# A change to a kernel

A Trainium2 kernel in Tile for eight cores. Each change is traced through the code before it is run; then its result is given, and at the end why.

## The inputs

From the reference program:

~~~python
kernel_name = 'mk_prb_d1_jaxref_r4_564115'
~~~

The reference program's inputs, by name, type and shape, before any split over the cores:

~~~text
L0_attn_x: bfloat16 [8, 1024, 256]
L0_attn_Wq: bfloat16 [256, 256]
L0_attn_bq: bfloat16 [256]
L0_attn_Wk: bfloat16 [256, 256]
L0_attn_bk: bfloat16 [256]
L0_attn_Wv: bfloat16 [256, 256]
L0_attn_bv: bfloat16 [256]
L0_attn_Wo: bfloat16 [256, 256]
L0_attn_bo: bfloat16 [256]
L0_attn_g1: bfloat16 [256]
L0_attn_b1: bfloat16 [256]
L0_attn_W1: bfloat16 [256, 1024]
L0_attn_c1: bfloat16 [1024]
L0_attn_W2: bfloat16 [1024, 256]
L0_attn_c2: bfloat16 [256]
L0_attn_g2: bfloat16 [256]
L0_attn_b2: bfloat16 [256]
L0_ffn_gate_w: bfloat16 [8, 256]
L0_ffn_expert_w: bfloat16 [8, 256, 256]
~~~

## The kernel

This version passes the check below.

~~~python
import ml_dtypes
import numpy as np
from concourse import bass, mybir
from concourse.libnrt import (
    PhysicalAddress,
    get_dma_mask_from_physical,
    logical_to_physical_core_id,
)
BF = mybir.dt.bfloat16
F32 = mybir.dt.float32
I32 = mybir.dt.int32
U32 = mybir.dt.uint32
ALU = mybir.AluOpType
ACTF = mybir.ActivationFunctionType
AX = mybir.AxisListType
S, D, H, HD, FFN, E, NT = 1024, 256, 16, 16, 1024, 8, 8
WIN = 160
PAD = 64
EPS = 1e-5
RANGE = 60
PRO = (64, 0)
def input_shard_spec():
    return {"L0_attn_x": (("core_a", "core_b", "hbm"), None, None)}
def _tables(nc):
    p = np.arange(128)[:, None]
    c = np.arange(32)[None, :]
    first = np.zeros((128, 128), np.float32)
    first[0] = 1.0
    tab = np.concatenate(
        [
            np.eye(128),
            c >= p % 32,
            c <= p % 32,
            first,
            np.broadcast_to(E - np.arange(E), (128, E)),
            (p % 64) // 16 == np.arange(4)[None, :],
            p < np.arange(128)[None, :],
            np.ones((128, 128)),
            np.broadcast_to(128 * np.arange(8), (128, 8)),
            np.broadcast_to(128 * np.tril(np.ones((8, 8)), -1).reshape(-1), (128, 64)),
            np.broadcast_to(np.arange(16), (128, 16)),
        ],
        axis=1,
    )
    return nc.inline_tensor(tab.astype(ml_dtypes.bfloat16), name="tab")
def _band(nc):
    d = np.arange(640)[None, :] - 256 - np.arange(128)[:, None]
    return nc.inline_tensor(np.where(np.abs(d) <= 64, 0.0, -1e30).astype(ml_dtypes.bfloat16), name="band")
def kernel(tc, ins, outs):
    nc = tc.nc
    out = outs[0]
    x = ins["L0_attn_x"]
    V, A, P, PE, SP = nc.vector, nc.scalar, nc.gpsimd, nc.tensor, nc.sync
    from contextlib import ExitStack
    es = ExitStack()
    with es:
        cp = es.enter_context(tc.sbuf_pool(name="const", bufs=1))
        wk = es.enter_context(tc.sbuf_pool(name="work", bufs=3))
        ps_s = es.enter_context(tc.psum_pool(name="ps_s", bufs=2))
        ps_m = es.enter_context(tc.psum_pool(name="ps_m", bufs=2))
        ps_av = es.enter_context(tc.psum_pool(name="ps_av", bufs=2))
        ET = mybir.EngineType
        es_ms = ExitStack()
        es_ms.enter_context(tc.manual_schedule(engines={ET.Pool, ET.SP, ET.PE}))
        def ct(shape, dt, name):
            return cp.tile(shape, dt, name=name)
        def zero(eng, ap):
            eng.memset(ap.bitcast(F32), 0.0)
        xt = ct([128, NT, D], BF, "xt")
        xv = x[:, :, :].rearrange("o (t p) d -> p (o t) d", p=128)
        tab = ct([128, 676], BF, "tabb")
        A.dma_start(out=tab[:], in_=_tables(nc)[:, :])
        for c in range(4):
            SP.dma_start(out=xt[:, 2 * c : 2 * c + 2, :], in_=xv[:, 2 * c : 2 * c + 2, :])
        def load_w(name, kt, n, eng):
            t = ct([128, kt, n], BF, name)
            eng.dma_start(out=t[:], in_=ins[name][:, :].rearrange("(k p) n -> p k n", p=128))
            return t
        ident = tab[:, 0:128]
        tri = tab[:, 128:192].rearrange("p (a c) -> p a c", a=2)
        firstrow = tab[:, 192:320]
        etab = tab[:, 320:328]
        upper = tab[:, 332:460]
        ones = tab[:, 460:588]
        thr = tab[:, 588:596]
        below = tab[:, 596:660].rearrange("p (e f) -> p e f", f=E)
        slot = tab[:, 660:676]
        Wk = load_w("L0_attn_Wk", 2, D, A)
        Wq = load_w("L0_attn_Wq", 2, D, A)
        Wv = load_w("L0_attn_Wv", 2, D, SP)
        def load_pp(name, k):
            t = ct([128, k], BF, name + "_b")
            SP.dma_start(out=t[:], in_=ins[name][:].rearrange("(k p) -> p k", p=128))
            return t
        def load_bc(name):
            t = ct([128, D], BF, name + "_r")
            SP.dma_start(out=t[:], in_=ins[name][:].partition_broadcast(128))
            return t
        def load_row(name):
            t = ct([1, D], BF, name + "_r")
            SP.dma_start(out=t[:], in_=ins[name][:].unsqueeze(0))
            return t
        bqb = load_pp("L0_attn_bq", 2)
        Wo = load_w("L0_attn_Wo", 2, D, SP)
        bvb = load_pp("L0_attn_bv", 2)
        bo = load_row("L0_attn_bo")
        gw = ct([E, D], BF, "gw")
        SP.dma_start(out=gw[:], in_=ins["L0_ffn_gate_w"][:, :])
        ew = ct([128, E, 2, D], BF, "ew")
        ewv = ins["L0_ffn_expert_w"][:, :, :].rearrange("e (f p) h -> p e f h", p=128)
        for c in range(2):
            SP.dma_start(out=ew[:, 4 * c : 4 * c + 4], in_=ewv[:, 4 * c : 4 * c + 4])
        W1 = load_w("L0_attn_W1", 2, FFN, SP)
        b1b = load_pp("L0_attn_b1", 2)
        g1b = load_pp("L0_attn_g1", 2)
        c1b = load_pp("L0_attn_c1", 8)
        c2 = load_row("L0_attn_c2")
        b1r = load_row("L0_attn_b1")
        b2 = load_bc("L0_attn_b2")
        g2 = load_bc("L0_attn_g2")
        W2 = load_w("L0_attn_W2", 8, D, SP)
        kx = ct([128, 2, 2, 16, 4, 32], BF, "kx")
        vs = ct([128, 4, NT, 4, 17], BF, "vs")
        vbdf = [ct([128, 4352], BF, f"vbd{hf}") for hf in range(2)]
        vbd = [v[:].rearrange("p (i s t g d) -> p i s t g d", i=4, s=4, t=4, g=4) for v in vbdf]
        qT = ct([128, 2, S + 2 * PAD], BF, "qT")
        nhalf = ct([128, 8], F32, "nhalf")
        epst = ct([128, 1], F32, "epst")
        sel = ct([128, 4], F32, "sel")
        bq = ct([128, 2], F32, "bq")
        g1 = ct([128, 2], F32, "g1")
        c1 = ct([128, 8], F32, "c1")
        xn = ct([128, NT, D], BF, "xn")
        xnT = ct([128, 2, S], BF, "xnT")
        es_at = ExitStack()
        atp = es_at.enter_context(tc.sbuf_pool(name="attn", bufs=1))
        NPT = 4
        PT = [atp.tile([128, 2, 4, 576], BF, name=f"PT{i}") for i in range(NPT)]
        wz = ct([128, 512], BF, "wz")
        zero(V, wz[:])
        P.memset(epst[:], EPS)
        P.memset(nhalf[:], -0.5)
        dummy = ct([128, 4], F32, "dummy")
        A.activation(dummy[:, 0:1], epst[:], ACTF.Sqrt)
        zero(P, qT[:, :, 0:PAD])
        zero(P, qT[:, :, PAD + S :])
        zero(P, vbdf[0][:])
        P.memset(vs[:, :, :, :, 16:17], 1.0)
        P.tensor_copy(sel[:], tab[:, 328:332])
        zero(P, vbdf[1][:])
        P.tensor_copy(bq[:], bqb[:])
        for t in PT:
            zero(P, t[:, 0, :, 0:64])
            zero(P, t[:, 0, :, 224:352])
            zero(P, t[:, 1, :, 160:288])
            zero(P, t[:, 1, :, 448:512])
        P.tensor_copy(g1[:], g1b[:])
        P.tensor_copy(c1[:], c1b[:])
        cb1 = ct([128, D], BF, "cb1")
        zero(P, cb1[:])
        P.tensor_tensor(out=cb1[0:1, :], in0=c2[:], in1=b1r[:], op=ALU.add)
        NJ = 15
        xs = nc.dram_tensor("xs", [NJ * 128, D], BF)
        ys = nc.dram_tensor("ys", [NJ * 128, D], BF)
        SP.dma_start(out=xs[:, :].rearrange("(j p) d -> p j d", p=128),
                     in_=wz[:, 0:D].unsqueeze(1).to_broadcast([128, NJ, D]))
        wps = ps_av.tile([128, 512], F32, name="av")
        for n in range(26):
            PE.matmul(wps[:], lhsT=wz[:, 0:128], rhs=wz[:], start=True, stop=True)
        mv0 = [wk.tile([128, 2, 2], F32, name=f"mv0{c}") for c in range(4)]
        sds = {}
        def ln0_stats(c):
            for j in range(2):
                st = wk.tile([128, 6], F32, name="st0")
                V.bn_stats(out=st[:], in_=xt[:, 2 * c + j, :])
                V.bn_aggr(out=mv0[c][:, j, :], in_=st[:])
            sds[c] = wk.tile([128, 2], F32, name="sd")
            A.activation(sds[c][:], mv0[c][:, :, 1], ACTF.Sqrt, bias=epst[:])
            if c == 3:
                A.activation(dummy[:, 2:4], sds[c][:], ACTF.Exp, scale=-1.0)
        def ln0_apply(c):
            V.reciprocal(out=mv0[c][:, :, 1], in_=sds[c][:])
            tp = ps_m.tile([128, 2, 256], BF, name="mm")
            for j in range(2):
                t = 2 * c + j
                V.tensor_scalar(
                    out=xn[:, t, :], in0=xt[:, t, :], scalar1=mv0[c][:, j, 0:1], scalar2=mv0[c][:, j, 1:2],
                    op0=ALU.subtract, op1=ALU.mult,
                )
                for k in range(2):
                    PE.transpose(
                        tp[:, k, 128 * j : 128 * j + 128],
                        xn[:, t, 128 * k : 128 * k + 128], ident,
                    )
            A.copy(xnT[:, :, 256 * c : 256 * c + 256], tp[:])
        def proj(hf, pts=(0, 1)):
            cs = slice(512 * hf, 512 * hf + 512)
            for pt in pts:
                pk = ps_s.tile([128, 2, 512], F32, name="s")
                for w, W in enumerate((Wk, Wq)):
                    for k in range(2):
                        PE.matmul(pk[:, w], lhsT=W[:, k, 128 * pt : 128 * pt + 128],
                                  rhs=xnT[:, k, cs], start=k == 0, stop=k == 1)
                kT = wk.tile([128, 16, 32], BF, name="kT")
                A.copy(kT[:].rearrange("p b j -> p (b j)"), pk[:, 0])
                for i in range(4):
                    V.tensor_scalar_mul(kx[:, hf, pt, :, i, :], kT[:], sel[:, i : i + 1])
                qo = qT[:, pt, PAD + 512 * hf : PAD + 512 * hf + 512]
                A.activation(qo, pk[:, 1], ACTF.Identity, bias=bq[:, pt : pt + 1])
        def vproj(t):
            pv = ps_av.tile([128, 4, 4, 16], F32, name="av")
            for k in range(2):
                PE.matmul(pv[:], lhsT=xnT[:, k, 128 * t : 128 * t + 128],
                          rhs=Wv[:, k, :].rearrange("p (g i d) -> p i g d", g=4, i=4),
                          start=k == 0, stop=k == 1)
            if t % 2:
                A.copy(vs[:, :, t, :, 0:16], pv[:])
            else:
                V.tensor_copy(vs[:, :, t, :, 0:16], pv[:])
        vdram = [nc.dram_tensor(f"vdram{hf}", [128, 1088], BF) for hf in range(2)]
        def vspread(hf):
            ts = slice(4 * hf, 4 * hf + 4)
            SP.dma_start(out=vdram[hf].rearrange("p (i t n) -> p i t n", i=4, t=4),
                         in_=vs[:, :, ts].rearrange("p i t g d -> p i t (g d)"))
            for i in range(4):
                SP.dma_start(
                    out=vbd[hf][32 * i : 32 * i + 32, i].rearrange("j s t g d -> j s (t g d)"),
                    in_=vdram[hf].rearrange("(s j) (i n) -> j i s n", s=4, i=4)[:, i])
        gT = ct([128, 2, E], BF, "gT")
        oh = ct([128, NT + 1, E], BF, "oh")
        P.memset(oh[:, NT, :], 0.0)
        posi = ct([128, NT], U32, "posi")
        tei = ct([1, 16], I32, "tei")
        xsb = ct([128, NJ, D], BF, "xsb")
        def gate_transpose():
            gp = ps_m.tile([128, 2, E], BF, name="mm")
            for k in range(2):
                PE.transpose(gp[:, k, :], gw[:, 128 * k : 128 * k + 128], ident[0:E, 0:E])
            A.copy(gT[:], gp[:])
        def gate_scores():
            sc = ps_m.tile([128, NT, E], F32, name="mm")
            for t in range(NT):
                for k in range(2):
                    PE.matmul(sc[:, t, :], lhsT=xnT[:, k, 128 * t : 128 * t + 128], rhs=gT[:, k, :],
                              start=k == 0, stop=k == 1)
            scs = wk.tile([128, NT, E], F32, name="scs")
            V.tensor_copy(scs[:], sc[:])
            mx = wk.tile([128, NT], F32, name="mx")
            V.tensor_reduce(out=mx[:], in_=scs[:], axis=AX.X, op=ALU.max)
            eq = wk.tile([128, NT, E], F32, name="eq")
            eb = etab.unsqueeze(1).to_broadcast([128, NT, E])
            V.tensor_tensor(out=eq[:], in0=scs[:], in1=mx[:].unsqueeze(2).to_broadcast([128, NT, E]), op=ALU.is_ge)
            V.tensor_tensor(out=eq[:], in0=eq[:], in1=eb, op=ALU.mult)
            code = wk.tile([128, NT], F32, name="code")
            V.tensor_reduce(out=code[:], in_=eq[:], axis=AX.X, op=ALU.max)
            V.tensor_tensor(out=oh[:, 0:NT, :], in0=code[:].unsqueeze(2).to_broadcast([128, NT, E]), in1=eb, op=ALU.is_equal)
        def gate_sort():
            rk = ps_m.tile([128, NT + 1, E], F32, name="mm")
            PE.matmul(rk[:], lhsT=upper, rhs=oh[:], start=True, stop=False)
            for t in range(NT):
                PE.matmul(rk[:, t + 1 :, :], lhsT=ones, rhs=oh[:, t : t + 1, :].to_broadcast([128, NT - t, E]),
                          start=False, stop=t == NT - 1)
            rks = wk.tile([128, NT + 1, E], F32, name="rks")
            V.tensor_copy(rks[:], rk[:])
            w = wk.tile([128, 16, E], F32, name="gw0")
            tl = wk.tile([128, E], F32, name="tl")
            V.tensor_tensor(out=w[:, 0:E, :], in0=rks[:, NT, :].unsqueeze(2).to_broadcast([128, E, 8]),
                            in1=thr.unsqueeze(1).to_broadcast([128, E, 8]), op=ALU.is_gt)
            V.tensor_reduce(out=tl[:], in_=w[:, 0:E, :], axis=AX.X, op=ALU.add)
            bs = wk.tile([128, E], F32, name="bs")
            V.tensor_tensor(out=w[:, 0:E, :], in0=below, in1=tl[:].unsqueeze(1).to_broadcast([128, E, E]), op=ALU.mult)
            V.tensor_reduce(out=bs[:], in_=w[:, 0:E, :], axis=AX.X, op=ALU.add)
            po = wk.tile([128, NT, E], F32, name="po")
            V.tensor_tensor(out=po[:], in0=rks[:, 0:NT, :], in1=bs[:].unsqueeze(1).to_broadcast([128, NT, E]), op=ALU.add)
            V.tensor_tensor(out=po[:], in0=po[:], in1=oh[:, 0:NT, :], op=ALU.mult)
            pos = wk.tile([128, NT], F32, name="pos")
            V.tensor_reduce(out=pos[:], in_=po[:], axis=AX.X, op=ALU.add)
            V.tensor_copy(posi[:], pos[:])
            sent = []
            for t in range(NT):
                d = P.indirect_dma_start(
                    out=xs[:, :], out_offset=bass.IndirectOffsetOnAxis(ap=posi[:, t : t + 1], axis=0),
                    in_=xn[:, t, :], in_offset=None)
                for o in sent:
                    tc.declare_no_dep(d.ins, o.ins, reason="distinct rows")
                sent.append(d)
            en = wk.tile([1, E], F32, name="en")
            V.tensor_single_scalar(en[:], bs[0:1, :], 1.0 / 128.0, op=ALU.mult)
            V.tensor_tensor(out=en[:], in0=en[:], in1=tl[0:1, :], op=ALU.add)
            V.tensor_tensor(out=w[0:1], in0=slot[0:1, :].unsqueeze(2).to_broadcast([1, 16, E]),
                            in1=en[:].unsqueeze(1).to_broadcast([1, 16, E]), op=ALU.is_ge)
            te = wk.tile([1, 16], F32, name="te")
            V.tensor_reduce(out=te[:], in_=w[0:1], axis=AX.X, op=ALU.add)
            V.tensor_single_scalar(te[:], te[:], float(E - 1), op=ALU.min)
            V.tensor_copy(tei[:], te[:])
        def load_sorted():
            for h in range(2):
                js = slice(8 * h, min(8 * h + 8, NJ))
                SP.dma_start(out=xsb[:, js, :], in_=xs[:, :].rearrange("(j p) d -> p j d", p=128)[:, js])
        weT = ct([128, E, 2, D], BF, "weT")
        xnb = ct([128, NT, D], BF, "xnb")
        base = ct([128, NT, D], BF, "base")
        c1f = ct([128, 8], F32, "c1f")
        W1g = ct([128, 2, FFN], BF, "W1g")
        dg1 = ct([128, 2, 128], BF, "dg1")
        def fold_wo():
            ro = wk.tile([128, D], BF, name="ro")
            rp = ps_m.tile([128, D], F32, name="mm")
            for k in range(2):
                PE.matmul(rp[:], lhsT=bvb[:, k : k + 1].to_broadcast([128, 128]), rhs=Wo[:, k, :],
                          start=k == 0, stop=False)
            PE.matmul(rp[:], lhsT=firstrow[0:1, :], rhs=bo[:], start=False, stop=True)
            A.copy(ro[:], rp[:])
            V.tensor_tensor(out=xnb[:], in0=xn[:], in1=ro[:].unsqueeze(1).to_broadcast([128, NT, D]), op=ALU.add)
        def fold_w1():
            c1p = ps_m.tile([128, 8], F32, name="mm")
            for f in range(8):
                for k in range(2):
                    PE.matmul(c1p[:, f : f + 1], lhsT=W1[:, k, 128 * f : 128 * f + 128], rhs=b1b[:, k : k + 1],
                              start=k == 0, stop=k == 1)
            V.tensor_tensor(out=c1f[:], in0=c1p[:], in1=c1[:], op=ALU.add)
            for k in range(2):
                V.tensor_scalar_mul(W1g[:, k, :], W1[:, k, :], g1[:, k : k + 1])
                V.tensor_scalar_mul(dg1[:, k, :], ident, g1[:, k : k + 1])
        def we_transpose(e):
            tp = ps_m.tile([128, 2, D], BF, name="mm")
            for k in range(2):
                for f in range(2):
                    PE.transpose(tp[:, k, 128 * f : 128 * f + 128], ew[:, e, f, 128 * k : 128 * k + 128], ident)
            if e % 2:
                A.copy(weT[:, e], tp[:])
            else:
                V.tensor_copy(weT[:, e], tp[:])
        def base_part(c):
            ts = slice(2 * c, 2 * c + 2)
            P.tensor_tensor(out=base[:, ts], in0=xn[:, ts], in1=xt[:, ts], op=ALU.add)
        n1T = ct([128, 2, S], BF, "n1T")
        rec = ct([128, NT, H], F32, "rec")
        obs, ots, us, mvs = {}, {}, {}, {}
        def pwin(tb, pr):
            return PT[tb % NPT][:, pr].rearrange("p g (k c) -> p g k c", c=288)[:, :, :, PRO[pr] : PRO[pr] + WIN]
        def scores(tb, pr, pt):
            v = pwin(tb, pr)
            sp = ps_s.tile([128, 2, 512], F32, name="s")
            for kk in range(2):
                kb = 4 * tb + 2 * pr + kk
                w0 = 32 * kb
                for rr in range(2):
                    PE.matmul(
                        sp[:, rr, WIN * kk : WIN * kk + WIN],
                        lhsT=kx[64 * rr : 64 * rr + 64, kb // 16, pt, kb % 16].rearrange("p i j -> p (i j)"),
                        rhs=qT[64 * rr : 64 * rr + 64, pt, w0 : w0 + WIN],
                        start=True, stop=True,
                    )
            A.activation(v[:, 2 * pt : 2 * pt + 2],
                         sp[:, :, 0 : 2 * WIN].rearrange("p r (k c) -> p r k c", c=WIN),
                         ACTF.Exp, scale=0.25)
        def mask(tb, pr):
            v = pwin(tb, pr)
            for a in range(2):
                (P if a and tb > 3 else V).tensor_tensor(
                    out=v[:, :, :, 128 * a : 128 * a + 32], in0=v[:, :, :, 128 * a : 128 * a + 32],
                    in1=tri[:, a, :].unsqueeze(1).unsqueeze(1).to_broadcast([128, 4, 2, 32]), op=ALU.mult)
        def attend(t, g, av):
            kbs = list(range(max(0, 4 * t - 2), min(31, 4 * t + 5) + 1))
            for n, kb in enumerate(kbs):
                tb, kk = kb // 4, kb % 4
                half = t - (tb - 1 if kk < 2 else tb)
                c0 = 256 * (kk % 2) + 128 * half
                PE.matmul(av[:, g], lhsT=PT[tb % NPT][:, kk // 2, g, c0 : c0 + 128],
                          rhs=vbd[kb // 16][:, :, kb % 4, kb // 4 % 4, g, :], start=n == 0, stop=n == len(kbs) - 1)
        def norm(t, av):
            avv = av[:].rearrange("p g i d -> p (g i) d")
            V.reciprocal(out=rec[:, t, :].unsqueeze(2), in_=avv[:, :, 16:17])
            obs[t] = wk.tile([128, H, HD], BF, name="ob")
            V.tensor_tensor(out=obs[t][:], in0=avv[:, :, 0:16],
                            in1=rec[:, t, :].unsqueeze(2).to_broadcast([128, H, HD]), op=ALU.mult)
        def o_transpose(t):
            tp = ps_m.tile([128, 2, 128], BF, name="mm")
            ob = obs[t][:].rearrange("p h d -> p (h d)")
            for k in range(2):
                PE.transpose(tp[:, k, :], ob[:, 128 * k : 128 * k + 128], ident)
            ots[t] = wk.tile([128, 2, 128], BF, name="OT")
            if t < 5:
                A.copy(ots[t][:], tp[:])
            else:
                V.tensor_copy(ots[t][:], tp[:])
        def o_proj(t):
            pa = ps_m.tile([128, D], F32, name="mm")
            for k in range(2):
                PE.matmul(pa[:], lhsT=ots[t][:, k, :], rhs=Wo[:, k, :], start=k == 0, stop=k == 1)
            us[t] = wk.tile([128, D], F32, name="u")
            V.tensor_tensor(out=us[t][:], in0=pa[:], in1=xnb[:, t, :], op=ALU.add)
            st = wk.tile([128, 6], F32, name="st1")
            mvs[t] = wk.tile([128, 2], F32, name="mv1")
            V.bn_stats(out=st[:], in_=us[t][:])
            V.bn_aggr(out=mvs[t][:], in_=st[:])
            V.tensor_scalar_add(mvs[t][:, 1:2], mvs[t][:, 1:2], EPS)
            P.tensor_tensor(out=mvs[t][:, 1:2], in0=mvs[t][:, 1:2], in1=nhalf[:, 0:1], op=ALU.pow)
        n1s = {}
        def ln1(t):
            n1s[t] = wk.tile([128, D], BF, name="n1")
            V.tensor_scalar(out=n1s[t][:], in0=us[t][:], scalar1=mvs[t][:, 0:1], scalar2=mvs[t][:, 1:2],
                            op0=ALU.subtract, op1=ALU.mult)
        def n1_transpose(t):
            th = ps_m.tile([128, 2, 128], BF, name="mm")
            for k in range(2):
                PE.transpose(th[:, k, :], n1s[t][:, 128 * k : 128 * k + 128], ident)
            if t < 4:
                A.copy(n1T[:, :, 128 * t : 128 * t + 128], th[:])
            else:
                V.tensor_copy(n1T[:, :, 128 * t : 128 * t + 128], th[:])
        moe = ct([128, NT, D], BF, "moe")
        ysb = ct([128, NJ, D], BF, "ysb")
        xsTs = {}
        regs = []
        def load_experts():
            _, vals = nc.values_load_multi_w_load_instructions(
                tei[0:1, 0:NJ], engines=[mybir.EngineType.PE], min_val=0, max_val=E - 1,
                skip_runtime_bounds_check_because="clamped to E - 1 above, and a sum of 0/1 flags is not negative")
            regs.extend(vals)
        def job_transpose(p):
            n = min(2, NJ - 2 * p)
            tp = ps_m.tile([128, 2, 2, 128], BF, name="mm")
            for q in range(n):
                for k in range(2):
                    PE.transpose(tp[:, q, k, :], xsb[:, 2 * p + q, 128 * k : 128 * k + 128], ident)
            xsTs[p] = wk.tile([128, 2, 2, 128], BF, name="xsT")
            A.copy(xsTs[p][:, 0:n], tp[:, 0:n])
        def job_matmul(p):
            n = min(2, NJ - 2 * p)
            pm = ps_m.tile([128, 2, D], F32, name="mm")
            for q in range(n):
                for k in range(2):
                    PE.matmul(pm[:, q], lhsT=xsTs[p][:, q, k, :], rhs=weT[:, bass.ds(regs[2 * p + q], 1), k, :],
                              start=k == 0, stop=k == 1)
            V.tensor_tensor(out=ysb[:, 2 * p : 2 * p + n, :], in0=pm[:, 0:n],
                            in1=b2[:].unsqueeze(1).to_broadcast([128, n, D]), op=ALU.add)
            if p in (3, 7):
                js = slice(8 * (p // 4), 2 * p + n)
                SP.dma_start(out=ys[:, :].rearrange("(j p) d -> p j d", p=128)[:, js], in_=ysb[:, js])
        def expert_gather(t):
            P.indirect_dma_start(
                out=moe[:, t, :], out_offset=None,
                in_=ys[:, :], in_offset=bass.IndirectOffsetOnAxis(ap=posi[:, t : t + 1], axis=0))
        ln0_stats(0)
        ln0_stats(1)
        ln0_apply(0)
        ln0_stats(2)
        ln0_apply(1)
        ln0_stats(3)
        ln0_apply(2)
        ln0_apply(3)
        for c in range(4):
            base_part(c)
        gate_transpose()
        for t in range(4):
            vproj(t)
        vspread(0)
        proj(0)
        gate_scores()
        vproj(4)
        scores(0, 0, 0)
        vproj(5)
        vproj(6)
        scores(0, 0, 1)
        mask(0, 0)
        vproj(7)
        vspread(1)
        scores(0, 1, 0)
        gate_sort()
        load_sorted()
        scores(0, 1, 1)
        mask(0, 1)
        proj(1, [0])
        scores(1, 0, 0)
        fold_wo()
        scores(1, 0, 1)
        mask(1, 0)
        proj(1, [1])
        scores(1, 1, 0)
        we_transpose(0)
        scores(1, 1, 1)
        mask(1, 1)
        jobs = list(range(8))
        pend = []
        def job_step():
            if jobs:
                j = jobs.pop(0)
                job_transpose(j)
                pend.append(j)
            if len(pend) > 1 or (pend and not jobs):
                job_matmul(pend.pop(0))
        okc = ct([128, NT], F32, "okc")
        flag = ct([1, 1], I32, "flag")
        def guard_tile(t):
            lo = wk.tile([128, H], F32, name="lo")
            V.tensor_single_scalar(lo[:], rec[:, t, :], 2.0**-RANGE, op=ALU.is_ge)
            V.scalar_tensor_tensor(out=lo[:], in0=rec[:, t, :], scalar=2.0**RANGE, in1=lo[:],
                                   op0=ALU.is_le, op1=ALU.mult)
            V.tensor_reduce(out=okc[:, t : t + 1], in_=lo[:], axis=AX.X, op=ALU.add)
        def guard_flag():
            okb = wk.tile([128, NT], BF, name="okb")
            V.tensor_copy(okb[:], okc[:])
            cnt = ps_m.tile([1, NT], F32, name="mm")
            PE.matmul(cnt[:], lhsT=ones[:, 0:1], rhs=okb[:], start=True, stop=True)
            cs = wk.tile([1, 1], F32, name="cs")
            V.tensor_reduce(out=cs[:], in_=cnt[:], axis=AX.X, op=ALU.add)
            V.tensor_copy(flag[:], cs[:])
        band = _band(nc)
        GT = ct([128, 4, 8, 256], BF, "GT")
        def ffn1(c, f2s=range(4)):
            for f2 in f2s:
                pf = ps_s.tile([128, 2, 512], F32, name="s")
                for w in range(2):
                    f = 2 * f2 + w
                    for k in range(2):
                        PE.matmul(pf[:, w, 0:256], lhsT=W1g[:, k, 128 * f : 128 * f + 128],
                                  rhs=n1T[:, k, 256 * c : 256 * c + 256], start=k == 0, stop=k == 1)
                for w in range(2):
                    f = 2 * f2 + w
                    A.activation(GT[:, c, f, :], pf[:, w, 0:256], ACTF.Gelu_apprx_tanh, bias=c1f[:, f : f + 1])
        def safe_attention(chunks):
            with tc.sbuf_pool(name="safe", bufs=1) as sf:
                ef = ew[:].rearrange("p e f h -> p (e f h)")
                bc = ef[:, 0:768].bitcast(F32)
                u = ef[:, 768:1280].bitcast(F32)
                kc = ef[:, 1280:1664].rearrange("p (c b j) -> p c b j", c=3, b=4)
                qc = ef[:, 1664:1792]
                ob = ef[:, 1792:2048].rearrange("p (g i d) -> p g i d", g=4, i=4)
                oT = ef[:, 2048:2304].rearrange("p (k q) -> p k q", k=2)
                n1 = ef[:, 2304:2560]
                n1c = ef[:, 2560:3072].rearrange("p (k q) -> p k q", k=2)
                w1c = ef[:, 3072:3328].rearrange("p (k q) -> p k q", k=2)
                xf = xsb[:].rearrange("p j d -> p (j d)")
                sc = xf[:, 0:1536].bitcast(F32).rearrange("p (r n) -> p r n", r=2)
                pb = xf[:, 1536:2304].rearrange("p (r n) -> p r n", r=2)
                pT = xf[:, 2304:3072].rearrange("p (r n) -> p r n", r=2)
                bias = xf[:, 3072:3712]
                A.dma_start(out=bias, in_=band[:, :])
                vc = sf.tile([128, 3, 2, 17], BF, name="vc")
                mx = sf.tile([128, 2], F32, name="smx")
                rc = sf.tile([128, 2], F32, name="rc")
                st = sf.tile([128, 6], F32, name="sst")
                mv = sf.tile([128, 2], F32, name="smv")
                def bound(v, hi):
                    return v.with_bounds(min_val=0, max_val=hi)
                with tc.For_i(0, NT, 1) as t:
                    T0 = bound(t - ((t + 7) >> 3) - ((t + 1) >> 3), NT - 3)
                    V.tensor_copy(bc, bias[:, bass.ds(bound((T0 - t) * 128 + 256, 256), 384)])
                    with tc.For_i(0, 8, 1) as n:
                        pt, i = bound(n >> 2, 1), bound(n % 4, 3)
                        V.tensor_copy(qc, qT[:, bass.ds(pt, 1), bass.ds(t * 128 + PAD, 128)]
                                      .rearrange("p o q -> p (o q)"))
                        for c in range(3):
                            Tc = T0 + c
                            V.tensor_copy(kc[:, c], kx[:, bass.ds(bound(Tc >> 2, 1), 1), bass.ds(pt, 1),
                                                       bass.ds(bound((Tc % 4) * 4, 12), 4), bass.ds(i, 1), :]
                                          .rearrange("p a b k i j -> p (a b k) (i j)"))
                        V.tensor_copy(vc[:], vs[:, bass.ds(i, 1), bass.ds(T0, 3), bass.ds(bound(pt * 2, 2), 2), :]
                                      .rearrange("p o t g d -> p (o t) g d"))
                        sp = ps_s.tile([128, 2, 512], F32, name="s")
                        for rr in range(2):
                            rows = slice(64 * rr, 64 * rr + 64)
                            PE.matmul(sp[:, rr, 0:384], lhsT=qc[rows], rhs=kc[rows], start=True, stop=True)
                        V.scalar_tensor_tensor(out=sc, in0=sp[:, :, 0:384], scalar=0.25,
                                               in1=bc.unsqueeze(1).to_broadcast([128, 2, 384]),
                                               op0=ALU.mult, op1=ALU.add)
                        V.tensor_reduce(out=mx[:], in_=sc, axis=AX.X, op=ALU.max)
                        V.tensor_tensor(out=sc, in0=sc,
                                        in1=mx[:].unsqueeze(2).to_broadcast([128, 2, 384]), op=ALU.subtract)
                        A.activation(pb, sc, ACTF.Exp)
                        tp = ps_m.tile([128, 2, 384], BF, name="mm")
                        for rr in range(2):
                            for c in range(3):
                                cs = slice(128 * c, 128 * c + 128)
                                PE.transpose(tp[:, rr, cs], pb[:, rr, cs], ident)
                        V.tensor_copy(pT, tp[:])
                        av = ps_av.tile([128, 2, 17], F32, name="av")
                        for rr in range(2):
                            for c in range(3):
                                PE.matmul(av[:, rr], lhsT=pT[:, rr, 128 * c : 128 * c + 128],
                                          rhs=vc[:, c, rr, :], start=c == 0, stop=c == 2)
                        V.reciprocal(out=rc[:].unsqueeze(2), in_=av[:, :, 16:17])
                        V.tensor_tensor(out=ob[:, bass.ds(bound(pt * 2, 2), 2), bass.ds(i, 1), :]
                                        .rearrange("p g o d -> p g (o d)"), in0=av[:, :, 0:16],
                                        in1=rc[:].unsqueeze(2).to_broadcast([128, 2, HD]), op=ALU.mult)
                    tp = ps_m.tile([128, 2, 128], BF, name="mm")
                    obf = ob.rearrange("p g i d -> p (g i d)")
                    for k in range(2):
                        PE.transpose(tp[:, k, :], obf[:, 128 * k : 128 * k + 128], ident)
                    V.tensor_copy(oT, tp[:])
                    pa = ps_m.tile([128, D], F32, name="mm")
                    for k in range(2):
                        PE.matmul(pa[:], lhsT=oT[:, k, :], rhs=Wo[:, k, :], start=k == 0, stop=k == 1)
                    V.tensor_tensor(out=u, in0=pa[:], in1=xnb[:, bass.ds(t, 1), :].rearrange("p o d -> p (o d)"), op=ALU.add)
                    V.bn_stats(out=st[:], in_=u)
                    V.bn_aggr(out=mv[:], in_=st[:])
                    V.tensor_scalar_add(mv[:, 1:2], mv[:, 1:2], EPS)
                    P.tensor_tensor(out=mv[:, 1:2], in0=mv[:, 1:2], in1=nhalf[:, 0:1], op=ALU.pow)
                    V.tensor_scalar(out=n1, in0=u, scalar1=mv[:, 0:1], scalar2=mv[:, 1:2],
                                    op0=ALU.subtract, op1=ALU.mult)
                    th = ps_m.tile([128, 2, 128], BF, name="mm")
                    for k in range(2):
                        PE.transpose(th[:, k, :], n1[:, 128 * k : 128 * k + 128], ident)
                    V.tensor_copy(n1T[:, :, bass.ds(t * 128, 128)], th[:])
                if chunks:
                    b1c = sf.tile([128, 1], F32, name="b1c")
                    with tc.For_i(0, 8 * chunks, 1) as n:
                        c, f = bound(n >> 3, chunks - 1), bound(n % 8, 7)
                        V.tensor_copy(n1c, n1T[:, :, bass.ds(bound(c * 256, 256 * chunks - 256), 256)])
                        V.tensor_copy(w1c, W1g[:, :, bass.ds(bound(f * 128, 896), 128)])
                        V.tensor_copy(b1c[:], c1f[:, bass.ds(f, 1)])
                        pf = ps_m.tile([128, 256], F32, name="mm")
                        for k in range(2):
                            PE.matmul(pf[:], lhsT=w1c[:, k, :], rhs=n1c[:, k], start=k == 0, stop=k == 1)
                        A.activation(GT[:, bass.ds(c, 1), bass.ds(f, 1), :].rearrange("p a b n -> p (a b n)"), pf[:],
                                     ACTF.Gelu_apprx_tanh, bias=b1c[:])
        fin = ct([128, NT, D], BF, "fin")
        def rest_of(t):
            P.tensor_tensor(out=base[:, t, :], in0=base[:, t, :], in1=moe[:, t, :], op=ALU.add)
        parts = [[0, 1], [2, 3], [4, 5], [6], [7]]
        mv2, cs2 = {}, {}
        p2s = {}
        def ffn2_mm(c):
            for t in parts[c]:
                if c in (1, 3, 4):
                    p2 = ps_av.tile([128, D], F32, name="av")
                else:
                    p2 = ps_m.tile([128, D], F32, name="mm")
                p2s[t] = p2
                PE.matmul(p2[:], lhsT=firstrow, rhs=cb1[:], start=True, stop=False)
                for k in range(2):
                    PE.matmul(p2[:, 128 * k : 128 * k + 128], lhsT=n1T[:, k, 128 * t : 128 * t + 128],
                              rhs=dg1[:, k, :], start=False, stop=False)
                for f in range(8):
                    PE.matmul(p2[:], lhsT=GT[:, t // 2, f, 128 * (t % 2) : 128 * (t % 2) + 128], rhs=W2[:, f, :],
                              start=False, stop=f == 7)
        def on_act(c, j):
            return (j == 1 and c in (1, 2)) or c == 3
        def ffn2_stat(c, j):
            t = parts[c][j]
            if j == 0:
                mv2[c] = wk.tile([128, 2, 2], F32, name="mv2")
                cs2[c] = []
            mv = mv2[c]
            st = wk.tile([128, 6], F32, name="st2")
            V.bn_stats(out=st[:], in_=p2s[t][:])
            V.bn_aggr(out=mv[:, j, :], in_=st[:])
            V.tensor_scalar_add(mv[:, j, 1:2], mv[:, j, 1:2], EPS)
            if on_act(c, j):
                cs2[c].append(None)
                return
            cg = wk.tile([128, D], BF, name=f"cg{j}")
            V.scalar_tensor_tensor(out=cg[:], in0=p2s[t][:], scalar=mv[:, j, 0:1], in1=g2[:],
                                   op0=ALU.subtract, op1=ALU.mult)
            cs2[c].append(cg)
        def ffn2_pow(c):
            n = len(parts[c])
            P.tensor_tensor(out=mv2[c][:, 0:n, 1], in0=mv2[c][:, 0:n, 1], in1=nhalf[:, 0:n], op=ALU.pow)
        def ffn2_fin(c):
            tiles = parts[c]
            n = len(tiles)
            for j, t in enumerate(tiles):
                if on_act(c, j):
                    mv = mv2[c]
                    nm = wk.tile([128, 1], F32, name="nm")
                    V.scalar_tensor_tensor(out=nm[:], in0=mv[:, j, 0:1], scalar=-1.0, in1=mv[:, j, 1:2],
                                           op0=ALU.mult, op1=ALU.mult)
                    n2 = wk.tile([128, D], BF, name="n2")
                    A.activation(n2[:], p2s[t][:], ACTF.Identity, scale=mv[:, j, 1:2], bias=nm[:])
            for j, t in enumerate(tiles):
                if on_act(c, j):
                    V.tensor_tensor(out=n2[:], in0=n2[:], in1=g2[:], op=ALU.mult)
                    V.tensor_tensor(out=fin[:, t, :], in0=n2[:], in1=base[:, t, :], op=ALU.add)
                    continue
                V.scalar_tensor_tensor(out=fin[:, t, :], in0=cs2[c][j][:], scalar=mv2[c][:, j, 1:2], in1=base[:, t, :],
                                       op0=ALU.mult, op1=ALU.add)
            SP.dma_start(out=out[0].rearrange("(t p) d -> p t d", p=128)[:, tiles[0] : tiles[0] + n],
                         in_=fin[:, tiles[0] : tiles[0] + n])
        def gather(cc, c):
            tiles = parts[c]
            ts = slice(tiles[0], tiles[-1] + 1)
            for arm in tc.SwitchCoreId([mybir.EngineType.Pool, mybir.EngineType.SP], n=256):
                node = arm.logical // 128
                r = arm.logical % 8
                lead = arm.logical % 128 - r
                dst = logical_to_physical_core_id(lead, node, trn_type="TRN2")
                if r == 0:
                    total = 0
                    for q in range(1, 8):
                        src = logical_to_physical_core_id(lead + q, node, trn_type="TRN2")
                        total += bin(get_dma_mask_from_physical(src, dst)).count("1")
                    cc.wait_inc(cc.sems[c], total, acquire=[recv[:, :, ts]])
                    for t in tiles:
                        SP.dma_start(
                            out=out[1:8].rearrange("q (t p) d -> p t q d", p=128)[:, t],
                            in_=recv[:, 1:8, t])
                else:
                    pa = PhysicalAddress.from_phys(dst)
                    mask = get_dma_mask_from_physical(arm.pa.phys, dst)
                    cc.remote_dma(
                        recv[:, r, ts], fin[:, ts],
                        remote_sem=cc.sems[c], pid=pa.pnc, routing_id=pa.rid, dma_engine_mask=mask)
        fill = []
        def filler(n=1):
            for _ in range(n):
                if fill:
                    fill.pop(0)()
        def step(t):
            if t < NT:
                av = ps_av.tile([128, 4, 4, 17], F32, name="av")
            if t == 3:
                load_experts()
            if 2 <= t:
                ln1(t - 2)
            for q in range(4):
                if t + 2 < NT:
                    scores(t + 2, q // 2, q % 2)
                    if q % 2:
                        mask(t + 2, q // 2)
                if t < NT:
                    attend(t, q, av)
                if q == 1 and 1 <= t <= NT:
                    o_transpose(t - 1)
                if q == 2 and 1 <= t <= NT:
                    o_proj(t - 1)
                filler()
                if q == 2:
                    for g in {6: (0, 1, 2), 7: (3, 4)}.get(t, ()):
                        expert_gather(g)
            if 2 <= t:
                n1_transpose(t - 2)
            if t < NT:
                norm(t, av)
                guard_tile(t)
        def ffn1_part(c, f2):
            return lambda: ffn1(c, [f2])
        for t in range(6):
            if t == 0:
                fill += [lambda e=e: we_transpose(e) for e in range(1, 8)] + [fold_w1]
            if t == 3:
                fill += [job_step] * 9
            step(t)
        assert not fill, len(fill)
        fill += [ffn1_part(c, f2) for c in range(2) for f2 in range(4)]
        step(6)
        step(7)
        es_at.close()
        recv = es.enter_context(tc.sbuf_pool(name="late", bufs=1)).tile([128, 8, NT, D], BF, name="recv")
        with tc.collective(replica_groups=[list(range(8))], shared_outs=[recv[:]], sems=len(parts)) as cc:
            cc.wait_entry_barrier(synchronizes=[recv[:]])
            for t in range(5, 7):
                expert_gather(t)
            fill += [ffn1_part(2, f2) for f2 in range(4)]
            filler()
            o_transpose(7)
            ln1(6)
            filler()
            n1_transpose(6)
            o_proj(7)
            filler()
            guard_flag()
            expert_gather(7)
            ln1(7)
            filler()
            n1_transpose(7)
            good = nc.values_load(flag[0:1, 0:1], min_val=0, max_val=S * H,
                                  skip_runtime_bounds_check_because="a sum of S * H flags that are 0 or 1")
            with tc.If(good < S * H):
                safe_attention(3)
            for t in range(NT):
                rest_of(t)
            es_ms.close()
            with tc.manual_schedule(engines={ET.Pool, ET.SP, ET.PE, ET.Activation, ET.DVE}):
                ffn2_mm(0)
                ffn1(3, [0, 1])
                ffn2_mm(1)
                ffn1(3, [2, 3])
                ffn2_mm(2)
                ffn2_mm(3)
                ffn2_mm(4)
                ffn2_stat(0, 0)
                ffn2_stat(0, 1)
                ffn2_pow(0)
                ffn2_fin(0)
                gather(cc, 0)
                ffn2_stat(1, 0)
                ffn2_stat(1, 1)
                ffn2_pow(1)
                ffn2_fin(1)
                gather(cc, 1)
                ffn2_stat(2, 0)
                ffn2_stat(2, 1)
                ffn2_pow(2)
                ffn2_stat(3, 0)
                ffn2_fin(2)
                ffn2_pow(3)
                gather(cc, 2)
                ffn2_stat(4, 0)
                ffn2_fin(3)
                ffn2_pow(4)
                gather(cc, 3)
                ffn2_fin(4)
                gather(cc, 4)
~~~

## The check

Each version is built for the chip and then run in the instruction-level simulator with its race detector on. The run must end, and the outputs must be finite and agree with the reference within bounds. A version can fail by a data race, a semaphore race, a deadlock, NaN or inf, wrong values, a read of memory that it has not written, or a refusal by the build. The simulator fills memory that was never written with NaN and refuses most reads of bytes that still belong to an earlier tile. Tile gives a tile its slot at its first write; tiles of one tag take their slots in the order in which the code first writes them, while other ready work may be reordered; a deadlock over slots is found when the kernel is built.

## Change 1, to the kernel above

~~~diff
--- before.py
+++ after.py
@@ -576,7 +576,7 @@
                                 cs = slice(128 * c, 128 * c + 128)
                                 PE.transpose(tp[:, rr, cs], pb[:, rr, cs], ident)
                         V.tensor_copy(pT, tp[:])
-                        av = ps_av.tile([128, 2, 17], F32, name="av")
+                        av = ps_s.tile([128, 2, 17], F32, name="s")
                         for rr in range(2):
                             for c in range(3):
                                 PE.matmul(av[:, rr], lhsT=pT[:, rr, 128 * c : 128 * c + 128],
@@ -624,10 +624,12 @@
         p2s = {}
         def ffn2_mm(c):
             for t in parts[c]:
-                if c in (1, 3, 4):
+                if c in (0, 2):
                     p2 = ps_av.tile([128, D], F32, name="av")
+                elif c in (1, 4):
+                    p2 = ps_m.tile([128, D], F32, name="mm")
                 else:
-                    p2 = ps_m.tile([128, D], F32, name="mm")
+                    p2 = ps_s.tile([128, D], F32, name="s")
                 p2s[t] = p2
                 PE.matmul(p2[:], lhsT=firstrow, rhs=cb1[:], start=True, stop=False)
                 for k in range(2):
@@ -636,6 +638,21 @@
                 for f in range(8):
                     PE.matmul(p2[:], lhsT=GT[:, t // 2, f, 128 * (t % 2) : 128 * (t % 2) + 128], rhs=W2[:, f, :],
                               start=False, stop=f == 7)
+        def ffn2_redo(tiles):
+            with tc.sbuf_pool(name="redo", bufs=1) as sf:
+                ef = ew[:].rearrange("p e f h -> p (e f h)")
+                gc, wc = ef[:, 3328:3584], ef[:, 3584:3840]
+                for t in tiles:
+                    PE.matmul(p2s[t][:], lhsT=firstrow, rhs=cb1[:], start=True, stop=False)
+                    for k in range(2):
+                        PE.matmul(p2s[t][:, 128 * k : 128 * k + 128], lhsT=n1T[:, k, 128 * t : 128 * t + 128],
+                                  rhs=dg1[:, k, :], start=False, stop=False)
+                with tc.For_i(0, 8, 1) as n:
+                    f = n.with_bounds(min_val=0, max_val=7)
+                    V.tensor_copy(gc, GT[:, 0, bass.ds(f, 1), :].rearrange("p b n -> p (b n)"))
+                    V.tensor_copy(wc, W2[:, bass.ds(f, 1), :].rearrange("p b n -> p (b n)"))
+                    for t in tiles:
+                        PE.matmul(p2s[t][:], lhsT=gc[:, 128 * t : 128 * t + 128], rhs=wc, start=False, stop=True)
         def on_act(c, j):
             return (j == 1 and c in (1, 2)) or c == 3
         def ffn2_stat(c, j):
@@ -750,30 +767,27 @@
         recv = es.enter_context(tc.sbuf_pool(name="late", bufs=1)).tile([128, 8, NT, D], BF, name="recv")
         with tc.collective(replica_groups=[list(range(8))], shared_outs=[recv[:]], sems=len(parts)) as cc:
             cc.wait_entry_barrier(synchronizes=[recv[:]])
-            for t in range(5, 7):
-                expert_gather(t)
             fill += [ffn1_part(2, f2) for f2 in range(4)]
             filler()
             o_transpose(7)
             ln1(6)
             filler()
+            o_proj(7)
+            expert_gather(5)
             n1_transpose(6)
-            o_proj(7)
             filler()
             guard_flag()
-            expert_gather(7)
+            filler()
             ln1(7)
-            filler()
+            ffn2_mm(0)
             n1_transpose(7)
             good = nc.values_load(flag[0:1, 0:1], min_val=0, max_val=S * H,
                                   skip_runtime_bounds_check_because="a sum of S * H flags that are 0 or 1")
             with tc.If(good < S * H):
                 safe_attention(3)
-            for t in range(NT):
-                rest_of(t)
+                ffn2_redo(parts[0])
             es_ms.close()
             with tc.manual_schedule(engines={ET.Pool, ET.SP, ET.PE, ET.Activation, ET.DVE}):
-                ffn2_mm(0)
                 ffn1(3, [0, 1])
                 ffn2_mm(1)
                 ffn1(3, [2, 3])
@@ -782,9 +796,15 @@
                 ffn2_mm(4)
                 ffn2_stat(0, 0)
                 ffn2_stat(0, 1)
+                rest_of(0)
+                rest_of(1)
                 ffn2_pow(0)
                 ffn2_fin(0)
                 gather(cc, 0)
+                for t in range(6, 8):
+                    expert_gather(t)
+                for t in range(2, 8):
+                    rest_of(t)
                 ffn2_stat(1, 0)
                 ffn2_stat(1, 1)
                 ffn2_pow(1)
~~~

### Trace

1. The diff, hunk by hunk.
- `safe_attention`: `av` moves from `ps_av` tag `av` to `ps_s` tag `s`.
- `ffn2_mm`: c 0 and 2 use `av`; c 1 and 4 use `mm`; c 3 uses `s`.
- New `ffn2_redo`: an empty pool, views `ef[:, 3328:3840]` of `ew`, and a `For_i` accumulating into `p2s[t]`.
- Tail of the collective: `expert_gather(5)` moves behind `o_proj(7)`, gathers 6 and 7 leave, `o_proj(7)` goes before `n1_transpose(6)`, the fillers shift, and `ffn2_mm(0)` goes before `n1_transpose(7)`.
- The `If` gains `ffn2_redo(parts[0])`. The `rest_of` loop and the old `ffn2_mm(0)` leave.
- Final block: `rest_of(0)` and `rest_of(1)` before `ffn2_pow(0)`; gathers 6 and 7 and `rest_of(2..7)` after `gather(cc, 0)`.

2. PSUM room. `s` holds [128,2,512] F32, 4 KiB or two banks, twice; `mm` and `av` are one bank, twice each. That is 4+2+2 = 8 banks, and no tag grows: [128,2,17] F32 is 136 bytes and [128,256] F32 is 1 KiB. The total stays 8.

3. Can the early `ffn2_mm(0)` get its slots? It takes both `av` slots, for t=0 and t=1. Their previous owners are the `av` tiles of steps 6 and 7, last read by `norm(6)` and `norm(7)`. Those reads are on VectorE and depend only on attention matmuls earlier in the PE order. No later PE instruction is needed, so the waits end.

4. Are its operands written? It reads `n1T` columns 0..255, from `n1_transpose(0)` in step 2 and `n1_transpose(1)` in step 3. It reads `GT[:, 0, f]`. Eight parts (c=0,1, f2=0..3) were queued before `step(6)`, and steps 6 and 7 call `filler()` four times each, so all eight are issued. `cb1`, `dg1` and `W2` come from setup and `fold_w1`. Every byte has a writer.

5. The fillers of the tail. Four `ffn1_part(2, f2)` are queued and four `filler()` calls remain: before `o_transpose(7)`, after `ln1(6)`, before `guard_flag` and after it. They read `n1T` tiles 4 and 5, whose transposes end steps 6 and 7. None is lost before `GT` chunk 2 is used by `ffn2_mm(2)`.

6. Does moving `o_proj(7)` ahead of `n1_transpose(6)` block? `o_proj(7)` needs `ots[7]`, copied from `o_transpose(7)`. Tag `u` has three slots; `us[7]` reuses that of `us[4]`, which `ln1(4)` read in step 6. `n1_transpose(6)` needs `n1s[6]`, written by `ln1(6)`, which depends on `us[6]` and the pow of step 7. `mm` goes tp(7), pa(7), th(6), count, th(7), each released by a copy or add needing no later PE work.

7. The `If` body. Both `av` slots now hold live partial sums, so a tile there would have had no slot; `av = ps_s.tile([128, 2, 17], F32, name="s")` avoids that. One trip of `n` uses `s` for `sp` and then `av`. `sp` is last read by the `scalar_tensor_tensor`, `av` by the multiply into `ob`. There are two slots and two tiles per trip, all released on VectorE inside the trip. The two `rr` groups share a bank: rr=0 finishes its three matmuls before rr=1 starts, so a cleared written-bit harms no open sum.

8. Is tile 0's early result stale if the fallback runs? `safe_attention(3)` rewrites `n1T` and `GT` chunks 0..2. `ffn2_redo` then restarts `p2s[0]` and `p2s[1]` with `start=True`, adds the two `dg1` products, and runs f=0..7. Trip 0 copies `GT[:, 0, 0]` and `W2[:, 0]`; trip 3 copies index 3; trip 7 copies index 7. Columns 128·t of `gc` match `128 * (t % 2)` for t=0,1.
On the chip `stop=True` in every trip is harmless: the Trainium skill, "PSUM — Partial Sum Buffer", states that the last flag acts as no flag and that a matmul without the first flag adds where the bit is set. The two sums sit in different banks. There the rerun equals the straight version.

9. Views of `ew`. Its row has 8·2·256 = 4096 elements; `gc` is 3328..3583 and `wc` 3584..3839. `safe_attention` ends at 3328, so nothing overlaps, and the last reader of `ew` before that is `we_transpose(7)`. The copies are BF16 SBUF on VectorE; the matmul operands are static [128,128] and [128,256]. The pool `redo` holds no tile; nothing is read from it.

10. Slots in the last block, PE order. `ffn1(3,[0,1])` uses two `s` tiles. `ffn2_mm(1)` puts t=2,3 in `mm`. `ffn1(3,[2,3])` uses two `s` tiles after the ACT reads. `ffn2_mm(2)` puts t=4,5 in `av` and waits for the reads of t=0,1: `ffn2_stat(0,0)` and `ffn2_stat(0,1)`, which write `cg` and leave no later PSUM read. These come first on VectorE and need only `ffn2_mm(0)`, already issued. t=6 takes an `s` slot after a Gelu activation. t=7 takes `mm` after `ffn2_stat(1,0)` releases t=2.

11. Could that last wait close a cycle? `ffn2_stat(1,0)` follows `ffn2_fin(0)` on VectorE, which needs `rest_of(0)`, `rest_of(1)` and `ffn2_pow(0)` on Pool. Those need gathers 0 and 1 and stat 0, not PE work for t=7. `ffn2_stat(4,0)`, which needs t=7, follows `ffn2_stat(1,0)` by a long way. VectorE order is stat0, fin0, stat1, fin1, stat2, stat3, fin2, stat4, fin3, fin4; each consumer's matmul is released by an earlier entry. No cycle.

12. Gathers 6 and 7 behind `gather(cc, 0)`. On the lead core `cc.wait_inc` may hold Pool or SP until seven peers send chunk 0. Each peer sends after its own `ffn2_fin(0)`, which needs nothing from the lead past the entry barrier. Thereafter `expert_gather(6)` and `expert_gather(7)` write `moe[:, 6]` and `moe[:, 7]`, and `rest_of(6)` and `rest_of(7)` read them after the tracked DMA wait. Gather 5 precedes `rest_of(5)` likewise. `ys`, `posi` and `moe` are not overwritten by the fallback, which reuses only `ew`, `xsb` and its own pool.

13. Is `base` complete before each output? `ffn2_fin(0)` reads tiles 0,1 after their `rest_of`; `ffn2_fin(1..4)` read 2..7 after the six issued ahead of `ffn2_stat(1,0)`. Each tile is added exactly once.

14. Bank sharing: t=6 is read by VectorE in stat and by ACT in fin; both touch one tile, and fin needs the pow of that stat, which orders them. Weighing: the riskiest new access is the pair of `av` banks held across the `If`, closed by moving the fallback's `av` to `s` and restarting the sums with `start=True`. A residual doubt is the builder's handling of the empty pool and of indirect DMAs after a core switch. The forecast is that the version passes.

Verdict before the run: it passes the check (chance of passing: 79 in 100).

### Result

The version passed the check.

## Why change 1 passed

A near version deadlocked:

~~~text
concourse.bass_interp.DeadlockException: Deadlock detected!
Tile av_1632 (needed by I-1587, BassTileLoopBlock from kernel.py::548) is waiting for a slot of tag 'av' (without tag= or offset=, a tile's tag is its name) of pool 'ps_av' (bufs=2); all of that tag's slots are held by av_1542, av_1554.
If the tiles on a line above must be live at the same time, raise bufs= for their tag or give some of them another tag.
Core 0, ins I-1659, BassTileLoopBlock from kernel.py::609 deadlocked waiting for instruction I-1657, InstTensorCopy from kernel.py::606 to complete in instruction I-1659
[cut]
~~~

From that version to this one:

~~~diff
--- before.py
+++ after.py
@@ -577,5 +577,5 @@
                                 PE.transpose(tp[:, rr, cs], pb[:, rr, cs], ident)
                         V.tensor_copy(pT, tp[:])
-                        av = ps_av.tile([128, 2, 17], F32, name="av")
+                        av = ps_s.tile([128, 2, 17], F32, name="s")
                         for rr in range(2):
                             for c in range(3):
~~~

The weak place is the conditional body. `ffn2_mm(0)` now stands before `tc.If(good < S * H)`, and its branch `if c in (0, 2)` puts tiles 0 and 1 in tag `av`. That pool has `bufs=2`, so both slots hold sums that `ffn2_redo(parts[0])` rewrites inside the `If` and `ffn2_stat(0, 0)` and `ffn2_stat(0, 1)` read after it. An `av` tile first written inside `safe_attention` would wait for releases that lie behind the very block that contains it.

`av = ps_s.tile([128, 2, 17], F32, name="s")` avoids this. Each head trip takes two `s` tiles from two slots, and both are released by VectorE reads in the same trip.

The near version differs in that line alone. Its message has `av_1632`, needed by a loop block, waiting while `av_1542, av_1554` hold every slot. These are likely the two `ffn2_mm(0)` tiles. The instruction that waits for a tensor copy is likely a consequence. The deciding rule, that a tag's live tiles cannot exceed its `bufs`, comes from the message. That deadlock was found at build, so no program reached a chip.

If the fallback runs on the chip, `start=True` in `ffn2_redo` restarts both sums and eight trips add every `f` once. No printed result shows which arm the check took.

The trace in hindsight. The forecast was right, and step 7 decided it: "Both `av` slots now hold live partial sums". The near version's message confirms that both slots were held. Only the word "partial" is wrong: `ffn2_mm(0)` issues every matmul of both sums, up to `f == 7`, before the `If`, so the sums are complete there and are held because they are read later.

Step 12 is false twice. It says "`cc.wait_inc` may hold Pool or SP", but by default that call executes nothing and holds no engine; it declares a count, and the lead's later DMAs out of `recv` wait for it. It also says the fallback "reuses only `ew`, `xsb` and its own pool", but the fallback also writes `n1T`, `GT`, tiles of `s` and `mm`, and the two sums in `av`. Its point that `ys`, `posi` and `moe` stay intact holds.

The pass settles the doubts of step 14 about the empty pool and the indirect DMAs after the core switch, as far as the build and the checked run go.

To carry over. When an accumulation is moved ahead of a conditional that can allocate from its PSUM tag, count the tiles held live across the block and those first written inside it against `bufs` of that tag.
